# Graph layer: typed edge attention, linear-attention mixing, gated feed-forward over nodes

A Trainium2 kernel in raw Bass, and a series of changes to it. Each change is traced through the code, then its result is given.

The kernel runs as consecutive `nc.Block` stages, each with its own semaphores from `sem`, and all five engines are ordered by explicit `wait_ge` and `then_inc` counts. In the middle stage the edges are scanned in 33 blocks of 12 columns, three groups of four: GpSimd gathers table rows, SyncE loads targets and query windows, ScalarE builds one-hot matrices with `Abs` and `Relu`, TensorE expands queries into PSUM, and VectorE forms the scores. The same stage then aggregates messages while `bodies` pipelines the node mixing of 25 tiles through the offsets `t0` to `t3`. The last stage uses `over` for pairs of tiles in two buffers. Scratch comes from the arenas `work` and `big`, whose columns are handed out again after each `reset()`, and `Chain` makes VectorE wait for its own earlier results.

## The inputs

The reference program's inputs, by name, type and shape:

~~~text
x: float32 [3125, 256]
src: int32 [50000]
dst: int32 [50000]
edge_attr_16: float32 [50000, 16]
edge_type_3: int32 [50000]
node_type_6: int32 [3125]
L0_gnn_Wk: float32 [6, 256, 256]
L0_gnn_bk: float32 [6, 256]
L0_gnn_Wq: float32 [6, 256, 256]
L0_gnn_bq: float32 [6, 256]
L0_gnn_Wv: float32 [6, 256, 256]
L0_gnn_bv: float32 [6, 256]
L0_gnn_relation_pri: float32 [3, 8]
L0_gnn_Wa: float32 [3, 32, 32]
L0_gnn_Wm: float32 [3, 32, 32]
L0_gnn_ln_g: float32 [256]
L0_gnn_ln_b: float32 [256]
L0_mix_Wqkv: float32 [768, 256]
L0_mix_ln1_g: float32 [256]
L0_mix_ln1_b: float32 [256]
L0_mix_W1: float32 [256, 256]
L0_mix_b1: float32 [256]
L0_mix_W2: float32 [256, 256]
L0_mix_b2: float32 [256]
L0_mix_ln2_g: float32 [256]
L0_mix_ln2_b: float32 [256]
L0_ffn_attention_mask: float32 [8, 1, 1, 128]
L0_ffn_wr: float32 [256, 1]
L0_ffn_br: float32 [1]
L0_ffn_w1: float32 [256, 1024]
L0_ffn_b1: float32 [1024]
L0_ffn_w2: float32 [1024, 256]
L0_ffn_b2: float32 [256]
~~~

## The kernel

This version passes the check below. Parts that the changes do not touch are left out, as marked.

~~~python
from contextlib import ExitStack
import numpy as np
import concourse.bass as bass
import concourse.mybir as mybir
F32 = mybir.dt.float32
I32 = mybir.dt.int32
BF16 = mybir.dt.bfloat16
ALU = mybir.AluOpType
ACT = mybir.ActivationFunctionType
AX = mybir.AxisListType.X
RMAX = bass.bass_isa.ReduceOp.max
RADD = bass.bass_isa.ReduceOp.add
ds = bass.ds
P = 128
N, D = 3125, 256
C = D // P
H, DK = 8, 32
NTY, ETY = 6, 3
NT = -(-N // P)
NP = NT * P
LAST = N - (NT - 1) * P
NS = (N + NTY * (P - 1)) // P
TW = (2 * ETY + 1) * D
E = 50000
EG = 4
GB = 3
EB = EG * GB
NB = -(-E // (P * EB))
ET = NB * EB
NG = ET // EG
WIN = 64
NPASS = -(-N // WIN)
ERAW = -(-ET // P)
F = 4 * D
FJ = F // P
KSEL = max(1, int(0.5 * N)) - 1
EPS_LN, EPS_ATTN = 1e-5, 1e-6
BIG = -3.0e38
def build(nc, a, out):
    def scratch(name, shape, dt=F32):
        return nc.dram_tensor(name, shape, dt, kind="Internal").ap()
# ... lines 42 to 47 left out
    with ExitStack() as ctx:
        def sb(name, shape, dt=F32):
            return ctx.enter_context(nc.sbuf_tensor(name, shape, dt))
        class Arena:
            def __init__(self, name, size):
                self.t, self.size, self.at = sb(name, [P, size]), size, 0
            def reset(self):
                self.at = 0
            def take(self, *shape):
                n = int(np.prod(shape))
                v = self.t[:, self.at:self.at + n]
                self.at += n
                assert self.at <= self.size, self.at
                if len(shape) == 2:
                    return v.rearrange("p (a b) -> p a b", b=shape[1])
                if len(shape) == 3:
                    return v.rearrange("p (a b c) -> p a b c", b=shape[1], c=shape[2])
                return v
# ... lines 66 to 70 left out
        ident = sb("ident", [P, P])
        ones = sb("ones", [P, P])
        wqkvT = sb("wqkvT", [P, C, 3 * D])
        w1T = sb("w1T", [P, C, D])
# ... lines 75 to 85 left out
        iota_p = sb("iota_p", [P, 1])
        iota_w = sb("iota_w", [P, WIN])
        nhalf = sb("nhalf", [P, NT])
        idx_k = sb("idx_k", [P, ET], I32)
        idx_v = sb("idx_v", [P, ET], I32)
        dstf = sb("dstf", [P, ET])
        typf = sb("typf", [P, ET])
        rel = sb("rel", [P, ET])
        base0 = sb("base0", [P, NG])
        base_f = sb("base_f", [P, NG])
        base_n = sb("base_n", [P, NG])
        base_i = sb("base_i", [P, NG], I32)
        bad = sb("bad", [P, 4])
        good = sb("good", [P, 1])
        eps = sb("eps", [P, 1])
        off = sb("off", [P, 1])
        npass_i = sb("npass_i", [P, 1], I32)
        kvd = sb("kvd", [P, C, 132])
        w_all = sb("w_all", [P, NT])
        sel = sb("sel", [P, NT])
        idxb = sb("idxb", [P, GB, EG], I32)
        wall = big.take(NTY, C, 3 * D)
        big.reset()
        sty = [big.take(ET, H) for _ in range(ETY)]
        big.reset()
        fw1 = big.take(C, F)
        fw2 = big.take(FJ, D)
# ... lines 113 to 117 left out
        valid = work.take(ET)
        iota_wi = work.take(WIN).bitcast(I32)
        iota_pi = work.take(1).bitcast(I32)
        perm_i = work.take(P).bitcast(I32)
# ... lines 122 to 156 left out
        smax, gmax, ssum, gsum = (sb(n, [P, ETY * H]) for n in ("smax", "gmax", "ssum", "gsum"))
        pos_i = sb("pos_i", [P, NT], I32)
        slot_ty = sb("slot_ty", [P, NS])
        slot_tyi = sb("slot_tyi", [P, NS], I32)
        from_i = sb("from_i", [P, NS], I32)
        to_i = sb("to_i", [P, NS], I32)
        idx_from = sb("idx_from", [P, 2], I32)
        idx_to = sb("idx_to", [P, 2], I32)
        bias6 = sb("bias6", [NTY, 3 * D])
        gath = work.take(EB, D)
        qwin = work.take(GB, D)
        dst_b = work.take(GB, EG * P).bitcast(I32)
        dist = work.take(GB, EG * P)
        ohT = work.take(GB, EG * P)
        prod = work.take(2, 2 * D)
        part = work.take(2, 2 * H)
        work.reset()
        gath2 = work.take(EB, D)
        onehot = [work.take(EG, WIN) for _ in range(GB)]
        msgs = [work.take(EG, D) for _ in range(GB)]
        qmin = work.take(D)
        qexp = work.take(D)
        qf = work.take(D)
        tx = work.take(D)
        x1 = work.take(D)
        hT = work.take(D)
        x2m = work.take(D)
        xa = work.take(D)
        xT2 = work.take(2 * D)
        den = work.take(H)
        sts, mvs, sd, rss = work.take(2, 6), work.take(2, 2), work.take(2), work.take(2)
        work.reset()
        ga = work.take(2, D)
        gb = work.take(2, D)
        xo = work.take(2, D)
        x3 = work.take(2, D)
        st3, mv3, rs3 = work.take(2, 6), work.take(2, 2), work.take(2, 2)
        st4, mv4, rs4 = work.take(2, 6), work.take(2, 2), work.take(2, 2)
        gate = work.take(2, 2)
        w_t = work.take(P)
        xo2 = work.take(D)
        fh = work.take(2, F)
        yb = work.take(2, D)
        rank = work.take(2, 2)
# ... lines 201 to 205 left out
        ps = [ctx.enter_context(nc.psum_tensor(f"ps{i}", [P, 512], F32)) for i in range(8)]
        stage_sems, stage_no, settled = [], [0], [None]
        def sem(name):
            stage_sems.append(nc.alloc_semaphore(name=f"s{stage_no[0]}_{name}"))
            return stage_sems[-1]
        def pair(name):
            return [sem(f"{name}0"), sem(f"{name}1")]
        def new_stage():
# ... lines 214 to 216 left out
            stage_sems.clear()
            stage_no[0] += 1
            settled[0] = sem("settled")
        def settle(eng):
            eng.sem_inc(settled[0], 1)
        class Tile:
            def __init__(self, i, k, n):
                self.i, self.k, self.n, self.t = i, k, n, 2 * i + k
            def at(self, d):
                j = self.k + d
                v = Tile(self.i + j // 2, j % 2, self.n)
                return None if isinstance(v.t, int) and not 0 <= v.t < self.n else v
        def over(eng, n, body):
            for t in range(2):
                body(Tile(0, t, n))
            end = (n - 1) // 2
            with eng.Fori(1, end) as i:
                body(Tile(i, 0, n))
                body(Tile(i, 1, n))
            for t in range(2 * end, n):
                body(Tile(t // 2, t % 2, n))
        def seen(eng, event, tile, unit=1):
            if tile is not None:
                eng.wait_ge(event[tile.k], unit * (tile.i + 1))
        def seen_all(eng, event, n, unit=1):
            seen(eng, event, Tile((n - 1) // 2, (n - 1) % 2, n), unit)
            seen(eng, event, Tile((n - 2) // 2, (n - 2) % 2, n), unit)
        class Chain:
            def __init__(self, eng, s):
                self.eng, self.s, self.base, self.n, self.start, self.per = eng, s, 0, 0, 0, None
            def __call__(self, ins):
                ins.then_inc(self.s, 1)
                self.n += 1
                self.eng.wait_ge(self.s, self.base + self.n)
            def turn(self, t, per):
                self.base, self.n, self.per = self.start + t * per, 0, per
            def close(self, runs):
# ... lines 254 to 256 left out
            def straight(self):
                self.start = self.base + self.n
                self.base, self.n = self.start, 0
        def chunks(v):
            return v.rearrange("p (c n) -> p c n", c=C)
        def grouped(v):
            return v.rearrange("p (g k) -> p g k", k=EG)
# ... lines 264 to 287 left out
        with nc.Block() as block:
# ... lines 289 to 323 left out
                def spread(dst, src, n):
                    sp.dma_start(dst, src.to_broadcast([P, n])).then_inc(s_vec, 16)
# ... lines 326 to 423 left out
                def body(t):
                    load(t.at(1))
                    store(t.at(-2))
# ... lines 427 to 444 left out
                def body(t):
                    front(t.at(1))
                    seen(act, acc_done, t.at(-2))
                    seen(act, k_ps, t)
                    act.activation(vf[t.k][:, :, 0:P], chunks(ps[4 + t.k][:, 0:D]), ACT.Copy).then_inc(v_done[t.k], 1)
                    seen(act, kf_done, t.at(-2))
                    seen(act, min_done, t)
                    act.activation(kexp[:, t.k, :], kmin[:, t.k, :], ACT.Exp).then_inc(exp_done[t.k], 1)
# ... lines 453 to 486 left out
            def _(pe):
# ... lines 488 to 492 left out
                pe.matmul(ps[7][:, 0:NTY * NT], tri, flat, start=True, stop=True)
                pe.matmul(ps[7][:, 256:256 + NTY * NT], ones[:, :], flat, start=True, stop=True).then_inc(s_tysum, 1)
                pe.wait_ge(s_rawf, 1)
                for j in range(3):
# ... lines 497 to 524 left out
                def body(t):
                    front(t.at(1))
                    seen(pe, xT_done, t)
                    seen(pe, kf_done, t.at(-2))
                    seen(pe, v_done, t.at(-2))
                    for j in range(2):
                        for ch in range(C):
                            ins = pe.matmul(ps[2 + 2 * j + t.k][:, 0:D], xT_s[:, t.k, ch * P:(ch + 1) * P],
                                            wqkvT[:, ch, (1 + j) * D:(2 + j) * D], start=(ch == 0), stop=(ch == C - 1))
                    ins.then_inc(k_ps[t.k], 1)
                    back(t.at(-1))
                front(Tile(0, 0, NT))
                over(pe, NT, body)
                back(Tile((NT - 1) // 2, 0, NT), LAST)
                pe.matmul(ps[6][:, 0:2 * 129], zero[:, 0:P], zero[:, 0:2 * 129], start=False, stop=True).then_inc(s_closed, 1)
                pe.wait_ge(s_permf, 1)
                pe.transpose(ps[7][:, 0:NS], perm_f[0:NS, :], ident[0:NS, 0:NS]).then_inc(s_permT, 1)
# ... lines 542 to 590 left out
            def _(dve):
# ... lines 592 to 665 left out
                def front(t):
# ... lines 667 to 669 left out
                    dve.tensor_scalar(row, row, mv_all[:, ds(t.t, 1), 0:1].rearrange("p a b -> p (a b)"),
                                      rstd_all[:, ds(t.t, 1)], ALU.subtract, ALU.mult).then_inc(xn_done[t.k], 1)
                def back(t):
                    if t is None:
# ... lines 674 to 678 left out
                def body(t):
                    front(t.at(1))
                    seen(dve, k_ps, t)
                    seen(dve, exp_done, t.at(-2))
                    dve.tensor_scalar(kmin[:, t.k, :], ps[2 + t.k][:, 0:D], 0.0, None, ALU.min).then_inc(min_done[t.k], 1)
                    back(t.at(-1))
# ... lines 685 to 730 left out
                one_hot(Tile(0, 0, NS))
                over(dve, NS, tables)
                k_out(Tile((NS - 1) // 2, 1, NS))
        new_stage()
# ... lines 735 to 739 left out
        pool_turn = sem("pool_turn")
        win_in, dstb_in, dist_done, oh_done, oh2, msg_done, agg_ps, agg_add = (
            [sem(f"{n}{g}") for g in range(GB)] for n in ("window", "targets", "distance", "onehotT", "onehot", "message",
                                                          "agg_ps", "agg_added"))
# ... lines 744 to 746 left out
        s_fw = sem("ffn_weights_in")
        m_xa, m_T, m_Tc, m_q, m_h, m_min, m_exp, m_gelu, m_kf, m_t, m_y, m_var, m_sd, m_x1, m_x1k, m_fin, m_tx = (
            sem(n) for n in ("mix_xn", "mix_T", "mix_Tc", "mix_q", "mix_h", "mix_min", "mix_exp", "mix_gelu", "mix_kf",
                             "mix_t", "mix_y", "mix_var", "mix_sd", "mix_x1", "mix_x1_kept", "mix_fin", "mix_tx"))
        def passes(eng, first, again):
            n = eng.value_load(npass_i[0:1, 0:1], min_val=1, max_val=NPASS)
            first()
            with eng.If(n > 1):
                with eng.Fori(1, n) as r:
                    again(r)
            return n
        def once(eng, event, t):
            if not (isinstance(t, int) and t < 0):
                eng.wait_ge(event, t + 1)
        def bodies(eng, body):
            for b in range(4):
                body(b, True)
            with eng.Fori(4, NT) as b:
                body(b, True)
            for b in range(NT, NT + 3):
                body(b, True)
            with eng.Fori(NT + 3, NB) as b:
                body(b, False)
        def tile_of(b, back):
            t = b - back
            return None if isinstance(t, int) and not 0 <= t < NT else t
        with nc.Block() as block:
            @block.sync
            def _(sp):
                def scan_pass(r):
                    sp.wait_ge(e1_base, r + 1)
                    settle(sp)
                    with sp.Fori(0, NB) as b:
                        i = r * NB + b
                        for g in range(GB):
                            at = sp.value_load(base_i[0:1, ds(b * GB + g, 1)], min_val=0, max_val=NP - WIN)
                            sp.wait_ge(oh_done[g], i + 1)
                            settle(sp)
                            sp.dma_start(dst_b[0:WIN, g, :],
                                         dst_d.rearrange("(g k) c -> g (k c)", k=EG)[ds(b * GB + g, 1), :]
                                         .to_broadcast([WIN, EG * P])).then_inc(dstb_in[g], 16)
                            sp.wait_ge(q_done[2 * g + 1], i + 1)
                            settle(sp)
                            sp.dma_start(qwin[0:WIN, g, :], tab_d[ds(at, WIN), 2 * ETY * D:TW]).then_inc(win_in[g], 16)
                passes(sp, lambda: scan_pass(0), scan_pass)
                sp.wait_ge(s_alpha, 1)
# ... lines 793 to 796 left out
            def _(pool):
                def gathers(index, idx_sem, got, dst, free):
                    def scan_pass(r):
                        with pool.Fori(0, NB) as b:
                            i = r * NB + b
                            for g in range(GB):
                                for s in sorted({free(EG * g + k) for k in range(EG)}, key=lambda s: s[0]):
                                    pool.wait_ge(s[1], i + 1)
                                settle(pool)
                                pool.tensor_copy(idxb[:, g, :], index[:, ds(b * EB + g * EG, EG)]).then_inc(idx_sem[g], 1)
                                pool.wait_ge(idx_sem[g], i + 1)
                                pool.sem_inc(pool_turn, 1)
                                for k in range(EG):
                                    pool.indirect_dma_start(dst[:, EG * g + k, :], None, table,
                                                            bass.IndirectOffsetOnAxis(ap=idxb[:, g, k:k + 1], axis=0)
                                                            ).then_inc(got[EG * g + k], 16)
                    return passes(pool, lambda: scan_pass(0), scan_pass)
                table = tab_d[0:N, :].rearrange("n (s d) -> (n s) d", d=D)
# ... lines 815 to 818 left out
                pool.partition_all_reduce(gsum[:, :], ssum[:, :], P, RADD).then_inc(s_gsum, 1)
                gathers(idx_v, e2_idx, e2_got, gath2, lambda k: (k // EG, msg_done[k // EG]))
            @block.scalar
            def _(act):
                for g in range(GB):
                    act.sem_inc(oh_done[g], 1)
                def scan_pass(r):
                    act.wait_ge(e1_base, r + 1)
                    settle(act)
                    with act.Fori(0, NB) as b:
                        i = r * NB + b
                        for g in range(GB):
                            act.wait_ge(oh_done[g], i + 1)
                            act.wait_ge(dstb_in[g], 16 * (i + 1))
                            settle(act)
                            act.activation(dist[0:WIN, g, :], dst_b[0:WIN, g, :], ACT.Abs,
                                           bias=base_n[0:WIN, ds(b * GB + g, 1)]).then_inc(dist_done[g], 1)
                            act.wait_ge(q_done[2 * g + 1], i + 1)
                            act.wait_ge(dist_done[g], i + 1)
                            act.activation(ohT[0:WIN, g, :], dist[0:WIN, g, :], ACT.Relu, bias=ones[0:WIN, 0:1],
                                           scale=-1.0).then_inc(oh_done[g], 1)
                passes(act, lambda: scan_pass(0), scan_pass)
                act.wait_ge(s_neg, 1)
                for t in range(ETY):
                    for h in range(H):
                        j = t * H + h
                        act.activation(sty[t][:, :, h], sty[t][:, :, h], ACT.Exp, bias=smax[:, j:j + 1],
                                       accum_out=ssum[:, j:j + 1]).then_inc(s_exp, 1)
                act.wait_ge(s_alpha, 1)
                def body(b, mix):
                    if not mix:
                        return
                    t0, t1, t2, t3 = (tile_of(b, n) for n in range(4))
                    if t0 is not None:
                        once(act, m_T, b - 1)
                        settle(act)
                        act.activation(xa.rearrange("p (a d) -> p a d", a=1), rows[:, ds(t0, 1), :], ACT.Copy).then_inc(m_xa, 1)
                    if t1 is not None or t3 is not None:
                        lo, hi = (0 if t1 is not None else 1), (2 if t3 is not None else 1)
                        once(act, m_var, b - 1)
                        act.activation(sd[:, lo:hi], mvs[:, lo:hi, 1], ACT.Sqrt, bias=eps[:, :]).then_inc(m_sd, 1)
                    if t0 is not None or t2 is not None:
                        lo, hi = (0 if t0 is not None else D), (2 * D if t2 is not None else D)
                        once(act, m_q, b - 1 if t0 is not None else NT - 1)
                        once(act, m_h, b - 3)
                        once(act, m_T, b)
                        act.activation(xT2[:, lo:hi], ps[5][:, lo:hi], ACT.Copy).then_inc(m_Tc, 1)
                    if t1 is not None:
                        once(act, m_x1, t1)
                        settle(act)
                        act.activation(rows[:, ds(t1, 1), :], x1.rearrange("p (a d) -> p a d", a=1), ACT.Copy
                                       ).then_inc(m_x1k, 1)
                    if t2 is not None:
                        once(act, m_y, t2 - 1)
                        once(act, m_h, t2)
                        for j in range(C):
                            ins = act.activation(hT[:, j * P:(j + 1) * P], ps[6][:, j * P:(j + 1) * P], ACT.Gelu,
                                                 bias=b1c[:, j:j + 1])
                        ins.then_inc(m_gelu, 1)
                    if t0 is not None:
                        once(act, m_kf, t0 - 1)
                        once(act, m_min, t0)
                        act.activation(qexp, qmin, ACT.Exp).then_inc(m_exp, 1)
                bodies(act, body)
            @block.tensor
            def _(pe):
                for s in q_done:
                    pe.sem_inc(s, 1)
                def scan_pass(r):
                    with pe.Fori(0, NB) as b:
                        i = r * NB + b
                        for g in range(GB):
                            pe.wait_ge(oh_done[g], i + 2)
                            pe.wait_ge(win_in[g], 16 * (i + 1))
                            for u in range(2):
                                pe.wait_ge(prod_done[2 * g + u], i + 1)
                                for k in range(2):
                                    e = 2 * u + k
                                    ins = pe.matmul(ps[2 * g + u][:, k * D:(k + 1) * D], ohT[0:WIN, g, e * P:(e + 1) * P],
                                                    qwin[0:WIN, g, :], start=True, stop=True)
                                ins.then_inc(q_done[2 * g + u], 1)
# ... lines 900 to 910 left out
                def body(b, mix):
                    t0, t1, t2, t3 = (tile_of(b, n) if mix else None for n in range(4))
                    sums(b, 0)
                    if t1 is not None:
                        once(pe, m_x1, t1 - 1)
                        once(pe, m_kf, t1)
                        for ch in range(C):
                            ins = pe.matmul(ps[4][:, ch * 132:(ch + 1) * 132], qf[:, ch * P:(ch + 1) * P], kvd[:, ch, :],
                                            start=True, stop=True)
                        ins.then_inc(m_t, 1)
                    if t3 is not None:
                        once(pe, m_fin, t3 - 1)
                        once(pe, m_gelu, t3)
                        for ch in range(C):
                            ins = pe.matmul(ps[7][:, 0:D], hT[:, ch * P:(ch + 1) * P], w2T[:, ch, :],
                                            start=(ch == 0), stop=(ch == C - 1))
                        ins.then_inc(m_y, 1)
                    sums(b, 1)
                    if t0 is not None or t2 is not None:
                        once(pe, m_Tc, b - 1)
                        if t0 is not None:
                            once(pe, m_xa, t0)
                        if t2 is not None:
                            once(pe, m_x1, t2)
                        settle(pe)
                        for src, lo, t in ((xa, 0, t0), (x1, D, t2)):
                            if t is not None:
                                for ch in range(C):
                                    ins = pe.transpose(ps[5][:, lo + ch * P:lo + (ch + 1) * P], src[:, ch * P:(ch + 1) * P],
                                                       ident[:, :])
                        ins.then_inc(m_T, 1)
                    sums(b, 2)
                    if t0 is not None:
                        once(pe, m_kf, t0 - 1)
                        once(pe, m_Tc, b)
                        for o in range(C):
                            for ch in range(C):
                                ins = pe.matmul(ps[3][:, o * P:(o + 1) * P], wqkvT[:, ch, o * P:(o + 1) * P],
                                                xT2[:, ch * P:(ch + 1) * P], start=(ch == 0), stop=(ch == C - 1))
                        ins.then_inc(m_q, 1)
                    if t2 is not None:
                        once(pe, m_gelu, t2 - 1)
                        once(pe, m_Tc, b)
                        for o in range(C):
                            for ch in range(C):
                                ins = pe.matmul(ps[6][:, o * P:(o + 1) * P], w1T[:, ch, o * P:(o + 1) * P],
                                                xT2[:, D + ch * P:D + (ch + 1) * P], start=(ch == 0), stop=(ch == C - 1))
                        ins.then_inc(m_h, 1)
                def again(r):
                    with pe.Fori(0, NB) as b:
                        for g in range(GB):
                            sums(r * NB + b, g)
                passes(pe, lambda: bodies(pe, body), again)
            @block.vector
            def _(dve):
                n = dve.value_load(npass_i[0:1, 0:1], min_val=1, max_val=NPASS)
                for s in prod_done + msg_done + agg_ps + agg_add:
                    dve.sem_inc(s, 1)
                c = Chain(dve, vc)
                c(dve.memset(eps[:, :], EPS_LN))
                c(dve.memset(scores, 0.0))
                c.straight()
                start = c.start
                def windows(base_sem):
                    c(dve.tensor_scalar(base_f[:, :], base0[:, :], good[:, :], off[:, :], ALU.mult, ALU.add))
                    c(relative(base_f))
                    c(dve.tensor_scalar(base_n[:, :], base_f[:, :], iota_p[:, :], -1.0, ALU.add, ALU.mult))
                    c(dve.scalar_tensor_tensor(off[:, :], bad[:, 1:2], float(WIN), off[:, :], ALU.mult, ALU.add))
                    dve.tensor_copy(base_i[:, :], base_f[:, :]).then_inc(base_sem, 1)
                def scan_pass(r):
                    c.base, c.n = start + r * (4 + 2 * GB * NB), 0
                    windows(e1_base)
                    with dve.Fori(0, NB) as b:
                        i = r * NB + b
                        c.base, c.n = start + r * (4 + 2 * GB * NB) + 4 + b * 2 * GB, 0
                        for q in range(2 * GB):
                            for k in range(2):
                                dve.wait_ge(e1_got[2 * q + k], 16 * (i + 1))
                            dve.wait_ge(q_done[q], i + 2)
                            dve.tensor_tensor(prod[:, q % 2, :], gath[:, 2 * q:2 * q + 2, :].rearrange("p k d -> p (k d)"),
                                              ps[q][:, :], ALU.mult).then_inc(prod_done[q], 1)
                            dve.wait_ge(prod_done[q], i + 2)
                            c(dve.tensor_reduce(part[:, q % 2, :], prod[:, q % 2, :].rearrange("p (s d) -> p s d", d=DK),
                                                AX, ALU.add))
                            sc = scores[:, ds(b * EB + 2 * q, 2), :]
                            ins = dve.tensor_tensor(sc, sc, part[:, q % 2, :].rearrange("p (k h) -> p k h", k=2), ALU.add)
                        ins.then_inc(e1_end, 1)
                scan_pass(0)
                with dve.If(n > 1):
                    with dve.Fori(1, n) as r:
                        scan_pass(r)
                dve.wait_ge(e1_end, n * NB)
# ... lines 1003 to 1028 left out
                def messages(i, b, g):
                    dve.wait_ge(agg_ps[g], i + 1)
                    settle(dve)
                    dve.tensor_tensor(onehot[g], iota_w[:, :].rearrange("p (a w) -> p a w", a=1).to_broadcast([P, EG, WIN]),
                                      rel[:, ds(b * EB + g * EG, EG)].rearrange("p (k w) -> p k w", w=1)
                                      .to_broadcast([P, EG, WIN]), ALU.is_equal).then_inc(oh2[g], 1)
                    for k in range(EG):
                        dve.wait_ge(e2_got[EG * g + k], 16 * (i + 1))
                    settle(dve)
                    dve.tensor_tensor(msgs[g].rearrange("p k (h d) -> p k h d", d=DK),
                                      gath2[:, EG * g:EG * (g + 1), :].rearrange("p k (h d) -> p k h d", d=DK),
                                      scores[:, ds(b * EB + EG * g, EG), :].rearrange("p k (h d) -> p k h d", d=1)
                                      .to_broadcast([P, EG, H, DK]), ALU.mult).then_inc(msg_done[g], 1)
                def add(i, g, at):
                    dve.wait_ge(agg_add[(g - 1) % GB], i + 1 + (g > 0))
                    dve.wait_ge(agg_ps[g], i + 2)
                    settle(dve)
                    win = cols[:, :, ds(at, WIN)]
                    dve.tensor_tensor(win, win, ps[g][:, 0:C * WIN].rearrange("p (c w) -> p c w", c=C), ALU.add
                                      ).then_inc(agg_add[g], 1)
                cs, cd = Chain(dve, vb), Chain(dve, vd)
                def body(b, mix):
                    t0, t1, t2, t3 = (tile_of(b, k) if mix else None for k in range(4))
                    m = cs
                    if mix and not isinstance(b, int):
                        m = cd
                        m.turn(b - 4, 8)
                    at = [dve.value_load(base_i[0:1, ds(b * GB + g, 1)], min_val=0, max_val=NP - WIN) for g in range(GB)]
                    messages(b, b, 0)
                    if t1 is not None:
                        once(dve, m_t, t1 - 1)
                        once(dve, m_exp, t1)
                        dve.scalar_tensor_tensor(qf, ps[3][:, 0:D], 0.0, qexp, ALU.max, ALU.add).then_inc(m_kf, 1)
                    messages(b, b, 1)
                    add(b, 0, at[0])
                    if t1 is not None:
                        once(dve, m_t, t1)
                        t3d = ps[4][:, 0:2 * 132].rearrange("p (c m) -> p c m", c=C)
                        m(dve.tensor_scalar(den.rearrange("p (c h) -> p c h", c=C), t3d[:, :, P:P + 4], EPS_ATTN, None, ALU.add))
                        m(dve.reciprocal(den, den))
                        m(dve.tensor_tensor(tx.rearrange("p (c h d) -> p c h d", c=C, d=DK),
                                            t3d[:, :, 0:P].rearrange("p c (h d) -> p c h d", d=DK),
                                            den.rearrange("p (c h d) -> p c h d", c=C, d=1).to_broadcast([P, C, 4, DK]),
                                            ALU.mult))
                        txa = tx.rearrange("p (a d) -> p a d", a=1)
                        dve.tensor_tensor(txa, txa, rows[:, ds(t1, 1), :], ALU.add).then_inc(m_tx, 1)
                    if t3 is not None:
                        once(dve, m_y, t3)
                        m(dve.tensor_tensor(x2m, ps[7][:, 0:D], vecs["L0_mix_b2"][:, :], ALU.add))
                        xm = x2m.rearrange("p (a d) -> p a d", a=1)
                        once(dve, m_x1k, t3)
                        settle(dve)
                        m(dve.tensor_tensor(xm, xm, rows[:, ds(t3, 1), :], ALU.add))
                    if t1 is not None:
                        once(dve, m_tx, t1)
                        settle(dve)
                        ins = dve.bn_stats(sts[:, 0, :], tx)
                    if t3 is not None:
                        ins = dve.bn_stats(sts[:, 1, :], x2m)
                    if t1 is not None or t3 is not None:
                        m(ins)
                        settle(dve)
                    if t1 is not None:
                        ins = dve.bn_aggr(mvs[:, 0, :], sts[:, 0, :])
                    if t3 is not None:
                        ins = dve.bn_aggr(mvs[:, 1, :], sts[:, 1, :])
                    if t1 is not None or t3 is not None:
                        ins.then_inc(m_var, 1)
                    messages(b, b, 2)
                    add(b, 1, at[1])
                    if t1 is not None or t3 is not None:
                        lo, hi = (0 if t1 is not None else 1), (2 if t3 is not None else 1)
                        once(dve, m_sd, b - 1)
                        m(dve.reciprocal(rss[:, lo:hi], sd[:, lo:hi]))
                    if t1 is not None:
                        dve.scalar_tensor_tensor(tx, tx, mvs[:, 0, 0:1], vecs["L0_mix_ln1_g"][:, :], ALU.subtract, ALU.mult)
                    if t3 is not None:
                        ins = dve.scalar_tensor_tensor(x2m, x2m, mvs[:, 1, 0:1], vecs["L0_mix_ln2_g"][:, :], ALU.subtract,
                                                       ALU.mult)
                        m(ins)
                    elif t1 is not None:
                        m(dve.tensor_copy(den[:, 0:1], den[:, 0:1]))
                    if t1 is not None:
                        once(dve, m_T, b if t2 is not None or t0 is not None else b - 1)
                        once(dve, m_x1k, t1 - 1)
                        dve.scalar_tensor_tensor(x1, tx, rss[:, 0:1], vecs["L0_mix_ln1_b"][:, :], ALU.mult, ALU.add
# ... lines 1115 to 1155 left out
        with nc.Block() as block:
# ... lines 1157 to 1176 left out
            def _(pool):
# ... lines 1178 to 1183 left out
                def rsqrt(t, mv, rs, var, done):
# ... lines 1185 to 1187 left out
                    settle(pool)
                    pool.tensor_scalar(rs[:, t.k, 1:2], mv[:, t.k, 1:2], EPS_LN, None, ALU.add).then_inc(done[t.k], 1)
                    pool.wait_ge(done[t.k], 2 * t.i + 1)
                    pool.tensor_tensor(rs[:, t.k, 0:1], rs[:, t.k, 1:2], nhalf[:, 0:1], ALU.pow).then_inc(done[t.k], 1)
                def body(t):
                    rsqrt(t.at(-1), mv4, rs4, ln4_var, ln4_rs)
                    rsqrt(t, mv3, rs3, ln3_var, ln3_rs)
                over(pool, NT, body)
                rsqrt(Tile((NT - 1) // 2, 0, NT), mv4, rs4, ln4_var, ln4_rs)
            @block.scalar
            def _(act):
                def take(t):
                    if t is None:
                        return
                    seen(act, ga_T, t.at(-2))
                    settle(act)
                    act.activation(chunks(ga[:, t.k, :]), cols[:, :, ds(t.t * P, P)], ACT.Copy).then_inc(ga_in[t.k], 1)
# ... lines 1205 to 1210 left out
                def body(t):
                    take(t.at(1))
                    put(t.at(-2))
                take(Tile(0, 0, NT))
                over(act, NT, body)
                put(Tile((NT - 2) // 2, 1, NT))
                put(Tile((NT - 1) // 2, 0, NT))
                act.wait_ge(s_gT, 1)
                act.activation(w_t[0:NT, :], ps[4][0:NT, 0:P], ACT.Copy).then_inc(s_gTc, 1)
                act.wait_ge(s_gin, 16)
                act.wait_ge(s_nw, 1)
                act.wait_ge(s_gst, 16)
                def ffn(t):
                    seen(act, out_ok, t.at(-2))
                    seen(act, cnt_ok, t.at(-1))
                    settle(act)
                    act.activation(scr_a[:, 0:N], w_b[:, 0:N], ACT.Sign, bias=nw[:, ds(t.t, 1)],
                                   accum_out=rank[:, t.k, 0:1]).then_inc(cnt_ok[t.k], 1)
                    seen(act, y_ps, t.at(-2))
                    seen(act, h_ps, t)
                    for j in range(FJ):
                        ins = act.activation(fh[:, t.k, j * P:(j + 1) * P], ps[2 * t.k + j // 4][:, (j % 4) * P:(j % 4 + 1) * P],
                                             ACT.Gelu_apprx_tanh, bias=fb1[:, j:j + 1])
                    ins.then_inc(h_ok[t.k], 1)
                over(act, NT, ffn)
            @block.tensor
            def _(pe):
                def turn(t, src, event, ready, used, bank):
                    if t is None:
                        return
                    seen(pe, ready, t)
                    seen(pe, used, t.at(-2))
                    settle(pe)
                    for ch in range(C):
                        ins = pe.transpose(ps[bank + t.k][:, ch * P:(ch + 1) * P], src[:, t.k, ch * P:(ch + 1) * P],
                                           ident[:, :])
                    ins.then_inc(event[t.k], 1)
                def body(t):
                    turn(t.at(-2), x3, x3_T, x3_ok, x3_Tc, 2)
                    turn(t, ga, ga_T, ga_in, gb_ok, 0)
                over(pe, NT, body)
                turn(Tile((NT - 2) // 2, 1, NT), x3, x3_T, x3_ok, x3_Tc, 2)
                turn(Tile((NT - 1) // 2, 0, NT), x3, x3_T, x3_ok, x3_Tc, 2)
                seen_all(pe, gate_ok, NT)
                pe.transpose(ps[4][0:NT, 0:P], w_all[:, :], ident[:, :]).then_inc(s_gT, 1)
# ... lines 1256 to 1268 left out
                def ffn(t):
                    up(t.at(1))
                    seen(pe, h_ok, t)
                    seen(pe, out_ok, t.at(-2))
                    for j in range(FJ):
                        ins = pe.matmul(ps[6 + t.k][:, 0:D], fh[:, t.k, j * P:(j + 1) * P], fw2[:, j, :],
                                        start=(j == 0), stop=(j == FJ - 1))
                    ins.then_inc(y_ps[t.k], 1)
                up(Tile(0, 0, NT))
                over(pe, NT, ffn)
            @block.vector
            def _(dve):
                c = Chain(dve, vc)
                def finish(t):
                    if t is None:
                        return
                    seen(dve, x3_T, t.at(-2))
                    dve.wait_ge(ln4_rs[t.k], 2 * t.i + 2)
                    dve.tensor_scalar(x3[:, t.k, :], gb[:, t.k, :], mv4[:, t.k, 0:1], rs4[:, t.k, 0:1], ALU.subtract,
                                      ALU.mult).then_inc(x3_ok[t.k], 1)
                    seen(dve, x3_ok, t)
                    settle(dve)
                    dve.tensor_tensor(rows[:, ds(t.t, 1), :], gb[:, ds(t.k, 1), :], x3[:, ds(t.k, 1), :], ALU.add)
                    c(dve.tensor_tensor_reduce(xo2, x3[:, t.k, :], wr[:, :], 1.0, 0.0, ALU.mult, ALU.add,
                                               gate[:, t.k, 0:1]))
                    settle(dve)
                    dve.tensor_tensor(w_all[:, ds(t.t, 1)], gate[:, t.k, 0:1], br[:, :], ALU.add).then_inc(gate_ok[t.k], 1)
                def combine(t):
                    if t is None:
                        return
                    dve.wait_ge(ln3_rs[t.k], 2 * t.i + 2)
                    g = gb[:, t.k, :]
                    c(dve.scalar_tensor_tensor(g, ps[t.k][:, 0:D], mv3[:, t.k, 0:1], vecs["L0_gnn_ln_g"][:, :],
                                               ALU.subtract, ALU.mult))
                    c(dve.scalar_tensor_tensor(g, g, rs3[:, t.k, 0:1], vecs["L0_gnn_ln_b"][:, :], ALU.mult, ALU.add))
                    seen(dve, x_in, t, 16)
                    c(dve.tensor_tensor(g, g, xo[:, t.k, :], ALU.add))
                    settle(dve)
                    ga3 = gb[:, ds(t.k, 1), :]
                    dve.tensor_tensor(ga3, ga3, rows[:, ds(t.t, 1), :], ALU.add).then_inc(gb_ok[t.k], 1)
                    seen(dve, gb_ok, t)
                    settle(dve)
                    c(dve.bn_stats(st4[:, t.k, :], g))
                    settle(dve)
                    dve.bn_aggr(mv4[:, t.k, :], st4[:, t.k, :]).then_inc(ln4_var[t.k], 1)
                cd3, cs3 = Chain(dve, vc), Chain(dve, vf3)
                def body(t):
                    nonlocal c
                    dynamic = not isinstance(t.t, int)
                    c = cd3 if dynamic else cs3
                    if dynamic:
                        c.turn(t.t - 2, 6)
                    finish(t.at(-2))
                    combine(t.at(-1))
                    seen(dve, ga_T, t)
                    settle(dve)
                    c(dve.bn_stats(st3[:, t.k, :], ps[t.k][:, 0:D]))
                    settle(dve)
                    dve.bn_aggr(mv3[:, t.k, :], st3[:, t.k, :]).then_inc(ln3_var[t.k], 1)
                    assert not dynamic or c.n == 6, c.n
# ... lines 1329 to 1359 left out
_INS = ["x", "src", "dst", "edge_type_3", "node_type_6", "L0_gnn_Wk", "L0_gnn_bk", "L0_gnn_Wq", "L0_gnn_bq",
# ... lines 1361 to 1363 left out
def kernel(**inputs):
# ... lines 1365 to 1374 left out
    for name, v in lay.items():
        arrays[f"in_{name}"] = v
        args[name] = nc.dram_tensor(f"in_{name}", v.shape, mybir.dt.from_np(v.dtype), kind="ExternalInput").ap()
    out = nc.dram_tensor("out_0", (N, D), F32, kind="ExternalOutput").ap()
# ... lines 1379 to 1382 left out
~~~

## The check

Each version is built for the chip and then run in the instruction-level simulator with its race detector on. The run must end, and the outputs must be finite and agree with the reference within bounds. A version can fail by a data race (a PSUM bank conflict among them), a semaphore race, a deadlock, NaN or inf, wrong values, a read of memory that it has not written, or a refusal by the build. The simulator fills memory that was never written with NaN and refuses most reads of bytes that still belong to an earlier tile.

## Change 1, to the kernel above

~~~diff
--- before.py
+++ after.py
@@ -759,9 +759,9 @@
             if not (isinstance(t, int) and t < 0):
                 eng.wait_ge(event, t + 1)
         def bodies(eng, body):
-            for b in range(4):
+            for b in range(3):
                 body(b, True)
-            with eng.Fori(4, NT) as b:
+            with eng.Fori(3, NT) as b:
                 body(b, True)
             for b in range(NT, NT + 3):
                 body(b, True)
@@ -1052,7 +1052,7 @@
                     m = cs
                     if mix and not isinstance(b, int):
                         m = cd
-                        m.turn(b - 4, 8)
+                        m.turn(b - 3, 8)
                     at = [dve.value_load(base_i[0:1, ds(b * GB + g, 1)], min_val=0, max_val=NP - WIN) for g in range(GB)]
                     messages(b, b, 0)
                     if t1 is not None:
@@ -1081,6 +1081,7 @@
                         m(dve.tensor_tensor(xm, xm, rows[:, ds(t3, 1), :], ALU.add))
                     if t1 is not None:
                         once(dve, m_tx, t1)
+                        dve.bn_stats(sts[:, 0, :], tx) if False else None
                         settle(dve)
                         ins = dve.bn_stats(sts[:, 0, :], tx)
                     if t3 is not None:
@@ -1284,8 +1285,10 @@
                         return
                     seen(dve, x3_T, t.at(-2))
                     dve.wait_ge(ln4_rs[t.k], 2 * t.i + 2)
-                    dve.tensor_scalar(x3[:, t.k, :], gb[:, t.k, :], mv4[:, t.k, 0:1], rs4[:, t.k, 0:1], ALU.subtract,
-                                      ALU.mult).then_inc(x3_ok[t.k], 1)
+                    c(dve.tensor_scalar(x3[:, t.k, :], gb[:, t.k, :], mv4[:, t.k, 0:1], rs4[:, t.k, 0:1], ALU.subtract,
+                                        ALU.mult).then_inc(x3_ok[t.k], 1)) if False else \
+                        dve.tensor_scalar(x3[:, t.k, :], gb[:, t.k, :], mv4[:, t.k, 0:1], rs4[:, t.k, 0:1], ALU.subtract,
+                                          ALU.mult).then_inc(x3_ok[t.k], 1)
                     seen(dve, x3_ok, t)
                     settle(dve)
                     dve.tensor_tensor(rows[:, ds(t.t, 1), :], gb[:, ds(t.k, 1), :], x3[:, ds(t.k, 1), :], ALU.add)
~~~

The dynamic loop of `bodies` starts at 3 instead of 4, `m.turn` follows with `b - 3`, and two conditional expressions on `False` are added. Two things are to be checked: whether every tile index and every `once` target in the bodies is right at `b` = 3 inside `Fori`, and whether the waits of `cd` on `vd` match its increments from the first turn.

Inside `Fori`, `tile_of` returns its index unchecked. At `b` = 3 the four tiles are 3, 2, 1 and 0; at `b` = 24 they are 24 to 21, all within 25. `once` skips only static negatives, so `once(pe, m_fin, t3 - 1)` becomes a wait for 0, met at once. `once(act, m_h, b - 3)` asks for 1, given by tile 0 in body 2. `once(act, m_var, b - 1)` asks for 3, one each from bodies 1 to 3. `once(act, m_T, b)` asks for 4, from bodies 0 to 3. Every target has its increments.

`cd` begins with `start` 0, so `m.turn(b - 3, 8)` gives base 0 at `b` = 3, 8 at 4 and 168 at 24. A full turn calls `m` eight times: `den`, its reciprocal, `tx`, `x2m`, `xm`, the `bn_stats`, `rss` and the scaled `x2m`. The waits are thus 1 to 8, then 9 to 16. `cs` counts each static call as it is built, so one body fewer leaves its waits equal to its increments.

Python evaluates only the `else` arm of both conditionals, so neither adds an instruction.

Verdict: it passes the check.

Result: the version passed the check.

## Change 2, on top of change 1

~~~diff
--- before.py
+++ after.py
@@ -97,7 +97,6 @@
         base_i = sb("base_i", [P, NG], I32)
         bad = sb("bad", [P, 4])
         good = sb("good", [P, 1])
-        eps = sb("eps", [P, 1])
         off = sb("off", [P, 1])
         npass_i = sb("npass_i", [P, 1], I32)
         kvd = sb("kvd", [P, C, 132])
@@ -166,7 +165,7 @@
         gath = work.take(EB, D)
         qwin = work.take(GB, D)
         dst_b = work.take(GB, EG * P).bitcast(I32)
-        dist = work.take(GB, EG * P)
+        dist = work.take(2, EG * P)
         ohT = work.take(GB, EG * P)
         prod = work.take(2, 2 * D)
         part = work.take(2, 2 * H)
@@ -185,6 +184,7 @@
         xT2 = work.take(2 * D)
         den = work.take(H)
         sts, mvs, sd, rss = work.take(2, 6), work.take(2, 2), work.take(2), work.take(2)
+        eps = work.take(1)
         work.reset()
         ga = work.take(2, D)
         gb = work.take(2, D)
@@ -226,7 +226,7 @@
                 j = self.k + d
                 v = Tile(self.i + j // 2, j % 2, self.n)
                 return None if isinstance(v.t, int) and not 0 <= v.t < self.n else v
-        def over(eng, n, body):
+        def over(eng, n, body, lead=0, lag=0):
             for t in range(2):
                 body(Tile(0, t, n))
             end = (n - 1) // 2
@@ -828,14 +828,13 @@
                     with act.Fori(0, NB) as b:
                         i = r * NB + b
                         for g in range(GB):
-                            act.wait_ge(oh_done[g], i + 1)
                             act.wait_ge(dstb_in[g], 16 * (i + 1))
                             settle(act)
-                            act.activation(dist[0:WIN, g, :], dst_b[0:WIN, g, :], ACT.Abs,
+                            act.activation(dist[0:WIN, g % 2, :], dst_b[0:WIN, g, :], ACT.Abs,
                                            bias=base_n[0:WIN, ds(b * GB + g, 1)]).then_inc(dist_done[g], 1)
                             act.wait_ge(q_done[2 * g + 1], i + 1)
                             act.wait_ge(dist_done[g], i + 1)
-                            act.activation(ohT[0:WIN, g, :], dist[0:WIN, g, :], ACT.Relu, bias=ones[0:WIN, 0:1],
+                            act.activation(ohT[0:WIN, g, :], dist[0:WIN, g % 2, :], ACT.Relu, bias=ones[0:WIN, 0:1],
                                            scale=-1.0).then_inc(oh_done[g], 1)
                 passes(act, lambda: scan_pass(0), scan_pass)
                 act.wait_ge(s_neg, 1)
@@ -856,7 +855,7 @@
                     if t1 is not None or t3 is not None:
                         lo, hi = (0 if t1 is not None else 1), (2 if t3 is not None else 1)
                         once(act, m_var, b - 1)
-                        act.activation(sd[:, lo:hi], mvs[:, lo:hi, 1], ACT.Sqrt, bias=eps[:, :]).then_inc(m_sd, 1)
+                        act.activation(sd[:, lo:hi], mvs[:, lo:hi, 1], ACT.Sqrt, bias=eps).then_inc(m_sd, 1)
                     if t0 is not None or t2 is not None:
                         lo, hi = (0 if t0 is not None else D), (2 * D if t2 is not None else D)
                         once(act, m_q, b - 1 if t0 is not None else NT - 1)
@@ -967,7 +966,7 @@
                 for s in prod_done + msg_done + agg_ps + agg_add:
                     dve.sem_inc(s, 1)
                 c = Chain(dve, vc)
-                c(dve.memset(eps[:, :], EPS_LN))
+                c(dve.memset(eps, EPS_LN))
                 c(dve.memset(scores, 0.0))
                 c.straight()
                 start = c.start
@@ -1223,7 +1222,6 @@
                 act.wait_ge(s_gst, 16)
                 def ffn(t):
                     seen(act, out_ok, t.at(-2))
-                    seen(act, cnt_ok, t.at(-1))
                     settle(act)
                     act.activation(scr_a[:, 0:N], w_b[:, 0:N], ACT.Sign, bias=nw[:, ds(t.t, 1)],
                                    accum_out=rank[:, t.k, 0:1]).then_inc(cnt_ok[t.k], 1)
~~~

The change moves `eps` into `work`, gives `dist` two slots indexed by `g % 2`, drops ScalarE's waits on `oh_done` and `cnt_ok`, and adds unused parameters to `over`. Two things are to be checked: whether writes to `dist` and `scr_a` stay ordered after earlier accesses of the same bytes, and whether `eps` lies clear of everything written in `work` until its last read.

With `g % 2`, groups 0 and 2 share slot 0 of `dist`. ScalarE's order in block `i` is `Abs` and `Relu` for groups 0, 1, 2, then `Abs` of group 0 in block `i + 1`. The group 2 `Abs` is safe behind the group 0 `Relu`: the wait on `dist_done[1]` covers an `Abs` queued after that `Relu` in a strict FIFO.

The next block's group 0 `Abs` overwrites slot 0 directly behind the group 2 `Relu` that reads it. It waits on `dstb_in[0]`, whose DMA SyncE issues after `oh_done[0]`, reaching the group 0 `Relu`. ScalarE's latest wait on itself, `dist_done[2]`, reaches only the group 2 `Abs`. The `Relu` signals `oh_done[2]`, which neither wait includes. The Trainium skill's page "ScalarE: Activation LUTs" says back-to-back ACTIVATEs overlap, so queue order does not finish the read. This is a race.

Dropping `cnt_ok` removes the direct wait between successive `Sign` writes of `scr_a`, but that block comes later. `eps` is clear: it sits at column 9500, and the scan layout now ends at 8992.

Verdict: it fails with a data race.

Result: the version failed with a data race.

~~~text
RaceCondition: Single-core race (core 0)
WRITE(work) without proper synchronization with prior op READ(work) which is Activation instruction #281, but this WRITE is only synchronized with Activation instructions through #280.
Prior Instruction I-2197 : ACT Activation wait:S[s2_distance2]>=R[Activation_tmp_2158] out=[dt.float32@work_set+7424:[[10240, 64], [1, 512]]] in=[dt.float32@work_set+5376:[[10240, 64], [1, 512]], dt.float32@ones_set:[[128, 64], [1, 1]], -1, 0] func=ActivationFunctionType.Relu  update:S[s2_onehotT2]++1
Current Instruction I-2170 : ACT Activation out=[dt.float32@work_set+5376:[[10240, 64], [1, 512]]] in=[dt.int32@work_set+3840:[[10240, 64], [1, 512]], dt.float32@base_n_set:R[Activation_tmp_2168][[99, 64], [1, 1]], 1, 0] func=ActivationFunctionType.Abs  update:S[s2_distance0]++1
~~~

## Change 3, on top of change 1

~~~diff
--- before.py
+++ after.py
@@ -226,7 +226,7 @@
                 j = self.k + d
                 v = Tile(self.i + j // 2, j % 2, self.n)
                 return None if isinstance(v.t, int) and not 0 <= v.t < self.n else v
-        def over(eng, n, body):
+        def over(eng, n, body, lead=0, lag=0):
             for t in range(2):
                 body(Tile(0, t, n))
             end = (n - 1) // 2
@@ -835,7 +835,7 @@
                                            bias=base_n[0:WIN, ds(b * GB + g, 1)]).then_inc(dist_done[g], 1)
                             act.wait_ge(q_done[2 * g + 1], i + 1)
                             act.wait_ge(dist_done[g], i + 1)
-                            act.activation(ohT[0:WIN, g, :], dist[0:WIN, g, :], ACT.Relu, bias=ones[0:WIN, 0:1],
+                            act.activation(ohT[0:WIN, g, :], dist[0:WIN, g % 2, :], ACT.Relu, bias=ones[0:WIN, 0:1],
                                            scale=-1.0).then_inc(oh_done[g], 1)
                 passes(act, lambda: scan_pass(0), scan_pass)
                 act.wait_ge(s_neg, 1)
~~~

The `Relu` that builds `ohT` now reads `dist` at `g % 2` while the `Abs` still writes it at `g`, and `over` gains two unused parameters. Two things are to be checked: whether for every `g` the slot that `Relu` reads holds the distances of that same `g`, and whether the wait on `dist_done[g]` covers the write of the slot read.

`Abs` writes `dist[0:WIN, g, :]`, slots 0, 1 and 2. `Relu` reads `dist[0:WIN, g % 2, :]`, slots 0, 1 and 0. For groups 0 and 1 the slots agree. For group 2 the `Relu` takes the distances of group 0, so its one-hot matrix belongs to other edges. That is a fault of values, seen only when outputs are compared after the run.

The group 2 `Relu` waits on `dist_done[2]`, which covers slot 2 and, by the FIFO, the earlier write of slot 0. The order that breaks is the next one. In block `i + 1` the group 0 `Abs` writes slot 0 again. Its `act.wait_ge(oh_done[g], i + 1)` asks for `i + 2` on `oh_done[0]`; with the seed of 1 that is the group 0 `Relu` of block `i`. `dstb_in[0]` stands behind the same semaphore on SyncE. The group 2 `Relu`, immediately ahead on the queue, increments `oh_done[2]` instead, and the last `dist_done[2]` wait reaches only the `Abs` before it. The write of slot 0 is unordered against that read, a race met while the scan is still running.

Verdict: it fails with a data race.

Result: the version failed with a data race.

~~~text
RaceCondition: Single-core race (core 0)
WRITE(work) without proper synchronization with prior op READ(work) which is Activation instruction #281, but this WRITE is only synchronized with Activation instructions through #280.
Prior Instruction I-2200 : ACT Activation wait:S[s2_distance2]>=R[Activation_tmp_2158] out=[dt.float32@work_set+7936:[[10240, 64], [1, 512]]] in=[dt.float32@work_set+5376:[[10240, 64], [1, 512]], dt.float32@ones_set:[[128, 64], [1, 1]], -1, 0] func=ActivationFunctionType.Relu  update:S[s2_onehotT2]++1
Current Instruction I-2171 : ACT Activation out=[dt.float32@work_set+5376:[[10240, 64], [1, 512]]] in=[dt.int32@work_set+3840:[[10240, 64], [1, 512]], dt.float32@base_n_set:R[Activation_tmp_2169][[99, 64], [1, 1]], 1, 0] func=ActivationFunctionType.Abs  update:S[s2_distance0]++1
~~~
